# A change to a kernel

A Trainium2 kernel in Tile for eight cores. Each change is traced through the code before it is run; then its result is given, and at the end why.

## The inputs

From the reference program:

~~~python
kernel_name = 'mk_macaron_d1_jaxref_r8_b7d470'
_drawn_inputs = setup_float32
def setup_float32(seed: int=0):
    np.random.seed(seed)
    _w = jnp.asarray
    def _L0_attn_setup():
        import jax, jax.numpy as jnp
        import numpy as np
        B, T, C = (4, 512, 128)
        H = 16
        D = C // H
        W_SCALE = 0.02
        key = jax.random.key(0)
        ks = jax.random.split(key, 9)
        inp = {'x': jax.random.normal(ks[0], (B, T, C), dtype=jnp.float32)}
        for i, nm in enumerate(['q', 'k', 'v', 'o']):
            inp[f'W{nm}'] = jax.random.normal(ks[1 + i], (C, C), dtype=jnp.float32) * W_SCALE
            inp[f'b{nm}'] = jnp.zeros((C,), dtype=jnp.float32)
        return inp
    _L0_attn_in = _L0_attn_setup()
    def _L0_ffn_setup():
        import jax, jax.numpy as jnp
        import numpy as np
        E = 8
        K = 2
        CAP_FACTOR = 1.0
        key = jax.random.key(0)
        k0, k1, k2, k3 = jax.random.split(key, 4)
        B, S, M, H = (4, 256, 128, 512)
        x = jax.random.normal(k0, (B, S, M), jnp.float32)
        wg = jax.random.normal(k1, (M, E), jnp.float32) * 0.02
        w1 = jax.random.normal(k2, (E, M, H), jnp.float32) * 0.02
        b1 = jnp.zeros((E, H), jnp.float32)
        w2 = jax.random.normal(k3, (E, H, M), jnp.float32) * 0.02
        b2 = jnp.zeros((E, M), jnp.float32)
        return {'x': x, 'wg': wg, 'w1': w1, 'b1': b1, 'w2': w2, 'b2': b2}
    _L0_ffn_in = _L0_ffn_setup()
    _d = {'L0_attn_x': _L0_attn_in['x'], 'L0_attn_Wq': _L0_attn_in['Wq'], 'L0_attn_bq': _L0_attn_in['bq'], 'L0_attn_Wk': _L0_attn_in['Wk'], 'L0_attn_bk': _L0_attn_in['bk'], 'L0_attn_Wv': _L0_attn_in['Wv'], 'L0_attn_bv': _L0_attn_in['bv'], 'L0_attn_Wo': _L0_attn_in['Wo'], 'L0_attn_bo': _L0_attn_in['bo'], 'L0_ffn_wg': _L0_ffn_in['wg'], 'L0_ffn_w1': _L0_ffn_in['w1'], 'L0_ffn_b1': _L0_ffn_in['b1'], 'L0_ffn_w2': _L0_ffn_in['w2'], 'L0_ffn_b2': _L0_ffn_in['b2']}
    _x0 = _d['L0_attn_x']
    _d['L0_attn_x'] = jax.random.normal(jax.random.fold_in(jax.random.key(0), 1), (8, 512, 128), dtype=_x0.dtype)
    del _x0
    return _d
def setup_float32(seed=0):
    import zlib
    import numpy as np
    out = dict(_drawn_inputs(seed))
    spreads = {'L0_attn_bq': (0.0, 2.0),
     'L0_attn_bk': (0.0, 2.0),
     'L0_attn_bv': (0.0, 0.369),
     'L0_attn_bo': (0.0, 0.1),
     'L0_ffn_b1': (0.0, 0.381),
     'L0_ffn_b2': (0.0, 0.1)}
    factors = {'L0_attn_Wq': 37.826, 'L0_attn_Wk': 23.844, 'L0_attn_Wv': 8.0}
    for name, (base, spread) in spreads.items():
        noise = np.random.default_rng([zlib.crc32(name.encode()), seed]).standard_normal(out[name].shape)
        drawn = base * np.exp(spread * noise) if base else spread * noise
        out[name] = jnp.asarray(drawn.astype(out[name].dtype))
    for name, factor in factors.items():
        out[name] = (out[name] * factor).astype(out[name].dtype)
    return out
def setup_inputs():
    return {k: jnp.asarray(v).astype(jnp.bfloat16) for k, v in setup_float32(0).items()}
~~~

## The kernel

This version passes the check below.

~~~python
import ml_dtypes
import numpy as np
import concourse.bass as bass
from concourse import mybir
from concourse.kernels.custom_comms.mesh import tile_mesh_allgather_device
BF = mybir.dt.bfloat16
F32 = mybir.dt.float32
ALU = mybir.AluOpType
ACTF = mybir.ActivationFunctionType
AX = mybir.AxisListType
GROUPS = [list(range(8))]
CAP = 1024.0
def input_shard_spec():
    return {"L0_attn_x": (("core_a", "core_b", "hbm"), None, None)}
def bc(ap, axis, n):
    a = ap.unsqueeze(axis)
    shape = list(a.shape)
    shape[axis] = n
    return a.to_broadcast(shape)
def kernel(tc, ins, outs):
    nc = tc.nc
    x, out = ins["L0_attn_x"], outs[0]
    p = np.arange(128)
    ident = np.eye(128)
    lstr = (p[:, None] < p[None, :]).astype(np.float64)
    blk16 = ((p[:, None] // 8) == np.arange(16)[None, :]).astype(np.float64)
    bmask = ((p[:, None] // 8) == (p[None, :] // 8)).astype(np.float64)
    fold = np.eye(128)
    fold[127, :] = -1.0
    fold[:, 127] = 0.0
    ctab = nc.inline_tensor(
        np.concatenate([ident, fold, lstr, bmask, blk16], 1).astype(ml_dtypes.bfloat16), name="ctab"
    )
    lt = np.zeros((8, 8, 128), np.float32)
    for me in range(8):
        lt[me, :me, :] = 1.0
    ltab = nc.inline_tensor(lt.astype(ml_dtypes.bfloat16), name="ltab")
    with (
        tc.sbuf_pool(name="const", bufs=1) as cp,
        tc.sbuf_pool(name="work", bufs=1) as wp,
        tc.sbuf_pool(name="hp", bufs=6) as hp,
        tc.sbuf_pool(name="prp", bufs=4) as prp,
        tc.psum_pool(name="pu", bufs=4) as pu,
        tc.psum_pool(name="py", bufs=2) as py,
        tc.psum_pool(name="pm", bufs=2) as pm,
    ):
        x_bf = cp.tile([128, 4, 128], BF, name="x_bf")
        xr = x[:, :, :].rearrange("b (p j) c -> p (b j) c", p=128)
        ct = cp.tile([128, 528], BF, name="ct")
        wg = cp.tile([128, 8], BF, name="wg")
        w1r = cp.tile([128, 8, 512], BF, name="w1r")
        w1b = cp.tile([128, 8, 512], BF, name="w1b")
        w1 = cp.tile([128, 8, 512], BF, name="w1")
        w2 = cp.tile([128, 8, 4, 128], BF, name="w2")
        wraw = cp.tile([128, 4, 128], BF, name="wraw")
        w1v = ins["L0_ffn_w1"][:, :, :].rearrange("e c h -> c e h")
        w2v = ins["L0_ffn_w2"][:, :, :].rearrange("e (p k) c -> p e k c", k=4)
        nc.sync.dma_start(out=x_bf[:, 0:2, :], in_=xr[:, 0:2, :])
        nc.scalar.dma_start(out=x_bf[:, 2:4, :], in_=xr[:, 2:4, :])
        nc.sync.dma_start(out=ct[:], in_=ctab[:, :])
        nc.scalar.dma_start(out=wg[:], in_=ins["L0_ffn_wg"][:, :])
        nc.gpsimd.dma_start(out=w1[127:128, :, :], in_=ins["L0_ffn_b1"][:, :].unsqueeze(0))
        nc.scalar.preload_act_table_set("natural_log_exp_and_others")
        def load_w1b(e):
            src = ins["L0_ffn_w1"][e, 127, :].unsqueeze(0).to_broadcast([127, 512])
            nc.sync.dma_start(out=w1b[0:127, e, :], in_=src)
        def load_w1(a, b):
            nc.sync.dma_start(out=w1r[:, a:b, :], in_=w1v[:, a:b, :])
        load_w1(0, 1)
        load_w1(1, 2)
        idn, fld, lst, bm, b16 = ct[:, 0:128], ct[:, 128:256], ct[:, 256:384], ct[:, 384:512], ct[:, 512:528]
        pid = nc.gpsimd.partition_id()
        lme = cp.tile([128, 128], BF, name="lme")
        b2s = cp.tile([128, 128], BF, name="b2s")
        nc.vector.memset(lme[:], 0.0)
        nc.vector.memset(b2s[:], 0.0)
        nc.gpsimd.dma_start(out=lme[0:8, :], in_=ltab[bass.ds(pid, 1), :, :].rearrange("o r p -> (o r) p"))
        nc.gpsimd.dma_start(out=b2s[0:8, :], in_=ins["L0_ffn_b2"][:, :])
        load_w1(2, 3)
        load_w1b(2)
        load_w1(3, 4)
        nc.sync.dma_start(out=w2[:, 0:2, :, :], in_=w2v[:, 0:2, :, :])
        load_w1(4, 5)
        load_w1b(4)
        nc.sync.dma_start(out=w2[:, 2:3, :, :], in_=w2v[:, 2:3, :, :])
        bkv = cp.tile([128, 256], BF, name="bkv")
        bq2 = cp.tile([128, 128], BF, name="bq2")
        bo = cp.tile([128, 128], BF, name="bo")
        def bias_rows():
            for t in (bkv, bq2, bo):
                nc.gpsimd.memset(t[:], 0.0)
            nc.gpsimd.memset(bkv[0:2, 0:128], 1.0)
            nc.gpsimd.memset(bq2[0:2, :], 1.0)
            nc.sync.dma_start(out=bkv[0:1, 0:128], in_=ins["L0_attn_bk"][:].unsqueeze(0))
            nc.sync.dma_start(out=bkv[0:1, 128:256], in_=ins["L0_attn_bv"][:].unsqueeze(0))
            nc.sync.dma_start(out=bq2[0:1, :], in_=ins["L0_attn_bq"][:].unsqueeze(0))
            nc.sync.dma_start(out=bo[0:1, :], in_=ins["L0_attn_bo"][:].unsqueeze(0))
        def late_loads():
            nc.vector.memset(w1r[0:1, 5, 0:2], 0.0)
            load_w1(5, 6)
            load_w1b(5)
            nc.sync.dma_start(out=w2[:, 3:4, :, :], in_=w2v[:, 3:4, :, :])
            load_w1(6, 7)
            load_w1b(6)
            nc.sync.dma_start(out=w2[:, 4:5, :, :], in_=w2v[:, 4:5, :, :])
            load_w1(7, 8)
            load_w1b(7)
            nc.sync.dma_start(out=w2[:, 5:6, :, :], in_=w2v[:, 5:6, :, :])
            nc.sync.dma_start(out=w2[:, 6:8, :, :], in_=w2v[:, 6:8, :, :])
            for i, n in enumerate("qkvo"):
                nc.sync.dma_start(out=wraw[:, i, :], in_=ins["L0_attn_W" + n][:, :])
        junk = cp.tile([128, 512], BF, name="junk")
        nc.vector.memset(junk[:], 1.0)
        epsr = cp.tile([1, 8], BF, name="epsr")
        for e in range(8):
            nc.vector.memset(epsr[:, e : e + 1], -1e-7 * e)
        e127 = cp.tile([1, 128], BF, name="e127")
        nc.vector.memset(e127[:], 0.0)
        nc.vector.memset(e127[:, 127:128], 1.0)
        epst = cp.tile([128, 1], F32, name="epst")
        nc.vector.memset(epst[:], 1e-5)
        neg1 = cp.tile([128, 1], F32, name="neg1")
        nc.vector.memset(neg1[:], -1.0)
        H0, H1 = slice(0, 2), slice(2, 4)
        G3, Q2, Q3 = slice(0, 3), slice(2, 3), slice(3, 4)
        UNITS = [(js, e) for js in (H0, Q2, Q3) for e in range(8)]
        xnf = []
        for i in range(2):
            t = wp.tile([128, 4, 128], BF, name="xnf%d" % i)
            nc.vector.memset(t[:, :, 127:128], 1.0)
            xnf.append(t)
        class Norm:
            def __init__(self, xin, xn, tg, ncol):
                self.xin, self.xn, self.tg, self.ncol = xin, xn, tg, ncol
                self.st = wp.tile([128, 4, 6], F32, name="st" + tg)
                self.mv = wp.tile([128, 4, 2], F32, name="mv" + tg)
                self.lg = wp.tile([128, 4], F32, name="lg" + tg)
                self.rs = wp.tile([128, 4], F32, name="rs" + tg)
                self.xt = wp.tile([128, 4, 128], BF, name="xt" + tg)
            def moments(self, js, src=None):
                for j in range(js.start, js.stop):
                    nc.vector.bn_stats(self.st[:, j, :], self.xin[:, j, :] if src is None else src[:, j - js.start, :])
            def aggregate(self, js):
                for j in range(js.start, js.stop):
                    nc.vector.bn_aggr(self.mv[:, j, :], self.st[:, j, :])
            def scales(self, js):
                self.aggregate(js)
                self.log(js)
                self.power(js)
            def log(self, js):
                nc.scalar.activation(self.lg[:, js], self.mv[:, js, 1], ACTF.Ln, bias=epst[:])
            def power(self, js):
                nc.scalar.activation(self.rs[:, js], self.lg[:, js], ACTF.Exp, scale=-0.5)
            def stats(self, js, src=None):
                self.moments(js, src)
                self.scales(js)
            def normalise(self, js, src=None):
                for j in range(js.start, js.stop):
                    x_j = self.xin[:, j, 0 : self.ncol] if src is None else src[:, j - js.start, 0 : self.ncol]
                    nc.vector.tensor_scalar(
                        self.xn[:, j, 0 : self.ncol], x_j,
                        self.mv[:, j, 0:1], self.rs[:, j : j + 1], ALU.subtract, ALU.mult,
                    )
            def transpose(self, js, on_act=False):
                n = js.stop - js.start
                tp = pm.tile([128, n, 128], BF, name="tp", tag="m")
                for j in range(js.start, js.stop):
                    nc.tensor.transpose(tp[:, j - js.start, :], self.xn[:, j, :], idn)
                if on_act:
                    nc.scalar.activation(self.xt[:, js, :], tp[:], ACTF.Copy)
                else:
                    nc.vector.tensor_copy(self.xt[:, js, :], tp[:])
            def apply(self, js, on_act=False):
                self.normalise(js)
                self.transpose(js, on_act)
        class Ffn:
            def __init__(self, xin, nrm, tg, res, pooled):
                self.xin, self.xt, self.tg, self.res = xin, nrm.xt, tg, res
                self.w1k = w1[:].rearrange("c e (p k) -> c e k p", k=4)
                self.hs = {}
                self.pooled = pooled
                self.ys = {}
                self.mx = wp.tile([128, 4, 8], F32, name="mx" + tg)
                self.acc = wp.tile([128, 4, 128], F32, name="acc" + tg)
                self.lps = None
                self.every = wp.tile([128, 32], BF, name="every" + tg)
                self.Gb = wp.tile([128, 4, 128], BF, name="Gb" + tg)
                nc.gpsimd.memset(self.every[:], 0.0)
                nc.gpsimd.memset(self.Gb[:], 0.0)
            def logits(self, js, top=True):
                if self.lps is None:
                    self.lps = pm.tile([128, 4, 8], F32, name="lps" + self.tg, tag="m")
                for j in range(js.start, js.stop):
                    nc.tensor.matmul(self.lps[:, j, :], lhsT=self.xt[:, j, :], rhs=wgf[:, 0:8], start=True, stop=False)
                    nc.tensor.matmul(self.lps[:, j, :], lhsT=self.xt[:, j, :], rhs=wgf[:, 8:16], start=False, stop=True)
                if top:
                    self.top2(js)
            def top2(self, js):
                for j in range(js.start, js.stop):
                    nc.vector.max(self.mx[:, j, :], self.lps[:, j, :])
            def onehots(self):
                tg, mx = self.tg, self.mx
                M = wp.tile([128, 4, 2, 8], BF, name="M" + tg)
                self.M = M
                self.d = wp.tile([128, 4], F32, name="d" + tg)
                nc.vector.tensor_tensor(M[:], bc(self.lps[:], 2, 2), bc(mx[:, :, 0:2], 3, 8), ALU.is_equal)
                Mf = M[:].rearrange("p j k e -> p j (k e)")
                self.Mf = Mf
                nc.vector.tensor_tensor(self.d[:], mx[:, :, 1], mx[:, :, 0], ALU.subtract)
            def counts(self):
                tg, Mf = self.tg, self.Mf
                cps = pm.tile([128, 2, 16], F32, name="cps", tag="m")
                for i in range(2):
                    nc.tensor.matmul(cps[:], lhsT=junk[:, 0:128], rhs=Mf[:, 2 * i : 2 * i + 2, :], start=(i == 0), stop=(i == 1))
                cnt = wp.tile([1, 32], BF, name="cnt" + tg)
                nc.vector.tensor_copy(cnt[:], cps[0:1].rearrange("p i f -> p (i f)"))
                self.cnt = cnt
                every = self.every[0:8, :]
                with tc.collective(replica_groups=GROUPS, shared_outs=[every], sems=1) as cc:
                    (recv,) = cc.sems
                    inc = cc.remote_dma_broadcast_einops(
                        every, cnt[:], remote_sem=recv, repeat="R p f -> S (R p) f"
                    )
                    cc.wait_inc(recv, inc, acquire=[every])
            def ratio(self):
                tg, mx = self.tg, self.mx
                self.ex = wp.tile([128, 4], F32, name="ex" + tg)
                nc.scalar.activation(self.ex[:], self.d[:], ACTF.Exp)
            def weights(self):
                tg, d, ex = self.tg, self.d, self.ex
                g = wp.tile([128, 4, 2], F32, name="g" + tg)
                nc.vector.tensor_scalar(d[:], ex[:], 1.0, 2.0, ALU.add, ALU.mult)
                nc.vector.reciprocal(g[:, :, 0], d[:])
                nc.vector.tensor_tensor(g[:, :, 1], g[:, :, 0], ex[:], ALU.mult)
                self.MG = wp.tile([128, 4, 2, 8], F32, name="MG" + tg)
                nc.vector.tensor_tensor(self.MG[:], self.M[:], bc(g[:], 3, 8), ALU.mult)
            def positions(self):
                Mf = self.Mf
                self.pos = pm.tile([128, 4, 16], F32, name="pos", tag="m")
                for j in range(4):
                    nc.tensor.matmul(self.pos[:], lhsT=lst, rhs=bc(Mf[:, j, :], 1, 4), start=(j == 0), stop=False)
                for j in range(3):
                    nc.tensor.matmul(self.pos[:, j + 1 : 4, :], lhsT=idn, rhs=bc(Mf[:, j, :], 1, 3 - j), start=False, stop=False)
            def gates(self):
                tg, every, pos = self.tg, self.every, self.pos
                for i in range(2):
                    nc.tensor.matmul(pos[:], lhsT=lme[:], rhs=bc(every[:, 16 * i : 16 * i + 16], 1, 4), start=False, stop=False)
                    nc.tensor.matmul(
                        pos[:, :, 8:16], lhsT=junk[:, 0:128], rhs=bc(every[:, 16 * i : 16 * i + 8], 1, 4), start=False, stop=(i == 1)
                    )
                V = wp.tile([128, 4, 16], F32, name="V" + tg)
                nc.vector.scalar_tensor_tensor(
                    V[:], pos[:], CAP, self.MG[:].rearrange("p j k e -> p j (k e)"), ALU.is_lt, ALU.mult
                )
                self.G = wp.tile([128, 4, 8], F32, name="G" + tg)
                nc.vector.tensor_tensor(self.G[:], V[:, :, 0:8], V[:, :, 8:16], ALU.add)
                nc.vector.tensor_tensor(self.Gb[:, :, 0:8], V[:, :, 0:8], V[:, :, 8:16], ALU.add)
            def bias2a(self):
                gtp = pm.tile([128, 4, 128], F32, name="gtp", tag="m")
                for j in range(4):
                    nc.tensor.matmul(gtp[:, j, :], lhsT=self.Gb[:, j, :], rhs=idn, start=True, stop=True)
                self.gt = wp.tile([128, 4, 128], BF, name="gt" + self.tg)
                nc.scalar.activation(self.gt[:], gtp[:], ACTF.Copy)
            def bias2b(self):
                bps = pm.tile([128, 4, 128], F32, name="bps", tag="m")
                for j in range(4):
                    nc.tensor.matmul(bps[:, j, :], lhsT=self.gt[:, j, :], rhs=b2s[:], start=True, stop=True)
                nc.vector.tensor_tensor(self.acc[:, H0, :], bps[:, H0, :], self.acc[:, H0, :], ALU.add)
                nc.vector.tensor_tensor(self.acc[:, H1, :], bps[:, H1, :], self.xin[:, H1, :], ALU.add)
            def up(self, u, between=None):
                js, e = UNITS[u]
                n = js.stop - js.start
                h = hp.tile([128, 4, 128 * n], BF, name="h", tag="h")
                self.hs[u] = h
                rhs = self.xt[:, js, :].rearrange("c j t -> c (j t)")
                kk = 4 // n
                for a in range(n):
                    ps = pu.tile([128, kk, 128 * n], F32, name="ups", tag="u")
                    for k in range(kk):
                        nc.tensor.matmul(ps[:, k, :], lhsT=self.w1k[:, e, kk * a + k, :], rhs=rhs, start=True, stop=True)
                    nc.scalar.activation(h[:, kk * a : kk * a + kk, :], ps[:], ACTF.Relu)
                    if a == 0 and between is not None:
                        between()
            def down(self, u):
                js, e = UNITS[u]
                n = js.stop - js.start
                y = py.tile([128, n, 128], F32, name="y", tag="y")
                self.ys[u] = y
                for j in range(n):
                    for k in range(4):
                        nc.tensor.matmul(
                            y[:, j, :], lhsT=self.hs[u][:, k, 128 * j : 128 * j + 128], rhs=w2[:, e, k, :],
                            start=(k == 0), stop=(k == 3),
                        )
            def combine(self, u):
                js, e = UNITS[u]
                n = js.stop - js.start
                y = self.ys[u]
                if u not in self.pooled:
                    for i in range(n):
                        j = js.start + i
                        nc.vector.scalar_tensor_tensor(
                            (self.res if e == 7 else self.acc)[:, j, :], y[:, i, :], self.G[:, j, e : e + 1],
                            (self.xin if u == 0 else self.acc)[:, j, :], ALU.mult, ALU.add,
                        )
                else:
                    pr = prp.tile([128, n, 128], F32, name="pr", tag="pr")
                    nc.vector.tensor_tensor(pr[:], y[:], bc(self.G[:, js, e], 2, 128), ALU.mult)
                    nc.gpsimd.tensor_tensor(self.acc[:, js, :], self.acc[:, js, :], pr[:], ALU.add)
            def run(self, n0, nd, hook):
                done = 0
                def lower(upto):
                    nonlocal done
                    while done < 24 and done <= upto:
                        if done >= nd:
                            self.down(done)
                        if done == 2:
                            self.bias2b()
                        self.combine(done)
                        hook("down", done)
                        if done == 0:
                            self.bias2a()
                        done += 1
                self.gates()
                for u in range(n0, 24):
                    self.up(u)
                    hook("up", u)
                    lower(min(u - 2 if u < 9 or u > 21 else u - 3, done + 1))
                hook("last", 23)
                lower(23)
        ENG = {mybir.EngineType.SP, mybir.EngineType.PE, mybir.EngineType.Activation, mybir.EngineType.DVE}
        with tc.manual_schedule(engines=ENG):
            def keep_warm(n):
                warm = py.tile([128, 512], F32, name="warm", tag="y")
                for i in range(n):
                    nc.tensor.matmul(warm[:], lhsT=junk[:, 0:128], rhs=junk[:], start=True, stop=True)
            def tick_over(n):
                warm = py.tile([128, 512], F32, name="warm", tag="y")
                for i in range(n):
                    nc.tensor.matmul(warm[:, 0:128], lhsT=junk[:, 0:128], rhs=junk[:, 0:128], start=True, stop=True)
            keep_warm(6)
            n1 = Norm(x_bf, xnf[0], "1", 127)
            n1.stats(H0)
            n1.stats(H1)
            wgp = pu.tile([128, 8], F32, name="wgp", tag="u")
            nc.tensor.matmul(wgp[:], lhsT=e127[:], rhs=epsr[:], start=True, stop=False)
            nc.tensor.matmul(wgp[:], lhsT=fld, rhs=wg[:], start=False, stop=True)
            wgf = cp.tile([128, 16], BF, name="wgf")
            x1 = wp.tile([128, 4, 128], F32, name="x1")
            f1 = Ffn(x_bf, n1, "1", x1, (2, 3, 4, 5))
            def fold_w1(e, on_act, pool=pu, tag="u"):
                wps = pool.tile([128, 512], F32, name="wps", tag=tag)
                nc.tensor.matmul(wps[:], lhsT=fld, rhs=w1r[:, e, :], start=True, stop=True)
                if on_act:
                    nc.scalar.activation(w1[0:127, e, :], wps[0:127, :], ACTF.Copy)
                else:
                    nc.vector.tensor_copy(w1[0:127, e, :], wps[0:127, :])
            def sub_w1(e, eng):
                eng.tensor_tensor(w1[0:127, e, :], w1r[0:127, e, :], w1b[0:127, e, :], ALU.subtract)
            n1.normalise(H0)
            nc.vector.tensor_copy(wgf[:, 0:8], wgp[:])
            n1.normalise(H1)
            nc.vector.tensor_tensor(wgf[:, 8:16], wgp[:], wgf[:, 0:8], ALU.subtract)
            fold_w1(0, True)
            n1.transpose(H0)
            n1.transpose(H1)
            fold_w1(1, False)
            sub_w1(2, nc.gpsimd)
            f1.logits(H0, False)
            f1.up(0)
            f1.logits(H1, False)
            f1.top2(slice(0, 4))
            f1.onehots()
            late_loads()
            f1.up(1, f1.ratio)
            f1.counts()
            bias_rows()
            fold_w1(3, False, py, "y")
            sub_w1(4, nc.gpsimd)
            f1.weights()
            f1.positions()
            f1.up(2)
            f1.down(0)
            f1.down(1)
            xn2 = wp.tile([128, 4, 128], BF, name="xn2")
            n2 = Norm(x1, xn2, "2", 128)
            xt2 = n2.xt
            fq = wp.tile([128, 512], BF, name="fq")
            eq = wp.tile([128, 512], F32, name="eq")
            rq = wp.tile([128, 512], F32, name="rq")
            fk = wp.tile([128, 4, 128], BF, name="fk")
            ek = wp.tile([128, 4, 128], F32, name="ek")
            rk = wp.tile([128, 4, 128], F32, name="rk")
            vv = wp.tile([128, 4, 144], BF, name="vv")
            nc.gpsimd.memset(vv[:, :, 128:144], 1.0)
            wt = cp.tile([128, 4, 128], BF, name="wt")
            def prep_attn():
                wps = pm.tile([128, 4, 128], BF, name="wtp", tag="m")
                for i in range(4):
                    nc.tensor.transpose(wps[:, i, :], wraw[:, i, :], idn)
                nc.vector.tensor_copy(wt[:], wps[:])
            kq = {}
            def project(js):
                n = js.stop - js.start
                alone = n == 1
                if alone:
                    both = pu.tile([128, 2, 128], F32, name="kq", tag="u")
                    kp, qp = both[:, 0:1, :], both[:, 1:2, :]
                    vp = py.tile([128, 1, 128], F32, name="v", tag="y")[:]
                else:
                    kp, vp, qp = (pu.tile([128, n, 128], F32, name="kvq", tag="u")[:] for i in range(3))
                qf = qp.rearrange("c j t -> c (j t)")
                kq[js.start] = kp, vp, qf
                def bias(w, y):
                    for i in range(n):
                        nc.tensor.matmul(
                            y[:, i, :], lhsT=junk[:, 0:128], rhs=bkv[:, 128 * w - 128 : 128 * w], start=(i == 0), stop=False
                        )
                def rows(w, y, last=True):
                    for i in range(n):
                        nc.tensor.matmul(
                            y[:, i, :], lhsT=xt2[:, js.start + i, :], rhs=wt[:, w, :], start=False, stop=last and i == n - 1
                        )
                def bias_q():
                    nc.tensor.matmul(qf, lhsT=bq2[:], rhs=junk[:, 0 : 128 * n], start=not alone, stop=False)
                def rows_q():
                    nc.tensor.matmul(
                        qf, lhsT=wt[:, 0, :], rhs=xt2[:, js, :].rearrange("c j t -> c (j t)"), start=False, stop=True
                    )
                if alone:
                    bias(1, kp)
                    bias_q()
                    bias(2, vp)
                    yield
                    rows(1, kp, False)
                    rows_q()
                    rows(2, vp)
                else:
                    bias(1, kp)
                    rows(1, kp)
                    bias_q()
                    rows_q()
                    yield
                    bias(2, vp)
                    rows(2, vp)
                yield
            def phi_k1(js):
                kp, vp, qp = kq[js.start]
                nc.vector.tensor_scalar(rk[:, js, :], kp, 1.0, None, ALU.min)
            def phi_ke(js):
                nc.scalar.activation(ek[:, js, :], rk[:, js, :], ACTF.Exp, bias=neg1[:])
            def phi_k2(js):
                nc.vector.tensor_tensor(fk[:, js, :], ek[:, js, :], kq[js.start][0], ALU.max)
            def copy_v(js):
                nc.scalar.activation(vv[:, js, 0:128], kq[js.start][1], ACTF.Copy)
            def phi_q1(js):
                ts = slice(128 * js.start, 128 * js.stop)
                nc.vector.tensor_scalar(rq[:, ts], kq[js.start][2], 1.0, None, ALU.min)
            def phi_qe(js):
                ts = slice(128 * js.start, 128 * js.stop)
                nc.scalar.activation(eq[:, ts], rq[:, ts], ACTF.Exp, bias=neg1[:])
            def phi_q2(js):
                ts = slice(128 * js.start, 128 * js.stop)
                nc.vector.tensor_tensor(fq[:, ts], eq[:, ts], kq[js.start][2], ALU.max)
            spun = {}
            def spin(n):
                if "t" not in spun:
                    spun["t"] = pm.tile([128, 512], F32, name="spun", tag="m")
                for i in range(n):
                    nc.tensor.matmul(spun["t"][:, 0:128], lhsT=junk[:, 0:128], rhs=junk[:, 0:128], start=True, stop=True)
            x1h = wp.tile([128, 4, 128], BF, name="x1h")
            x1l = wp.tile([128, 4, 128], BF, name="x1l")
            def split(js):
                nc.gpsimd.tensor_copy(x1h[:, js, :], x1[:, js, :])
                nc.gpsimd.tensor_tensor(x1l[:, js, :], x1[:, js, :], x1h[:, js, :], ALU.subtract)
            T0, T1 = slice(0, 1), slice(1, 2)
            steps = {
                4: [prep_attn],
                7: [lambda: n2.moments(T0), lambda: split(H0)],
                8: [lambda: n2.moments(T1)],
                9: [lambda: n2.aggregate(H0), lambda: n2.log(H0)],
                10: [lambda: n2.power(H0)],
                11: [lambda: n2.normalise(T0)],
                12: [lambda: n2.normalise(T1)],
                13: [lambda: n2.transpose(H0)],
                15: [lambda: n2.moments(Q2), lambda: split(Q2)],
                16: [lambda: n2.aggregate(Q2), lambda: n2.log(Q2)],
                17: [lambda: n2.power(Q2)],
                18: [lambda: n2.normalise(Q2)],
                20: [lambda: n2.transpose(Q2)],
            }
            def hook1(what, u):
                if what == "up" and 3 <= u <= 5:
                    sub_w1(u + 2, nc.vector)
                if what == "down":
                    for step in steps.get(u, ()):
                        step()
            aps = {}
            def out_bias(js):
                aps[js.start] = py.tile([128, 2, 128], F32, name="aps", tag="y")
                y = aps[js.start][:]
                nc.tensor.matmul(y, lhsT=idn, rhs=x1h[:, js, :], start=True, stop=False)
                nc.tensor.matmul(y, lhsT=idn, rhs=x1l[:, js, :], start=False, stop=False)
                for i in range(2):
                    nc.tensor.matmul(y[:, i, :], lhsT=junk[:, 0:128], rhs=bo[:], start=False, stop=False)
            f1.run(3, 2, hook1)
            n2.moments(Q3)
            n2.scales(Q3)
            proj = project(G3)
            next(proj)
            phi_k1(G3)
            phi_ke(G3)
            next(proj)
            proj = project(Q3)
            next(proj)
            n2.normalise(Q3)
            n2.transpose(Q3, True)
            spin(6)
            split(Q3)
            phi_q1(G3)
            phi_qe(G3)
            phi_k2(G3)
            next(proj)
            out_bias(H0)
            copy_v(G3)
            phi_k1(Q3)
            phi_ke(Q3)
            phi_q1(Q3)
            copy_v(Q3)
            phi_k2(Q3)
            phi_qe(Q3)
            phi_q2(G3)
            spin(7)
            kv = pm.tile([128, 144], F32, name="kv", tag="m")
            for j in range(4):
                nc.tensor.matmul(kv[:], lhsT=fk[:, j, :], rhs=vv[:, j, :], start=(j == 0), stop=(j == 3))
            kvm = wp.tile([128, 144], BF, name="kvm")
            nc.vector.tensor_tensor(kvm[:], kv[:], ct[:, 384:528], ALU.mult)
            phi_q2(Q3)
            out_bias(H1)
            o = wp.tile([128, 4, 128], BF, name="o")
            den = wp.tile([128, 4, 16], F32, name="den")
            rden = wp.tile([128, 4, 16], F32, name="rden")
            lden = wp.tile([128, 4, 16], F32, name="lden")
            ot = wp.tile([128, 4, 128], BF, name="ot")
            x2 = wp.tile([128, 4, 128], F32, name="x2")
            n3 = Norm(x2, xnf[1], "3", 127)
            x3 = wp.tile([128, 4, 128], BF, name="x3")
            f2 = Ffn(x2, n3, "3", x3, ())
            nps = {}
            def numden(js):
                nps[js.start] = pu.tile([128, 2, 144], F32, name="nps", tag="u")
                for i in range(2):
                    j = js.start + i
                    nc.tensor.matmul(
                        nps[js.start][:, i, :], lhsT=fq[:, 128 * j : 128 * j + 128], rhs=kvm[:],
                        start=True, stop=True,
                    )
            def clamp(js):
                nc.vector.tensor_scalar(den[:, js, :], nps[js.start][:, :, 128:144], 1e-6, None, ALU.max)
            def invert(js):
                nc.vector.reciprocal(rden[:, js, :], den[:, js, :])
            def invert_by_log(js):
                nc.scalar.activation(lden[:, js, :], den[:, js, :], ACTF.Ln)
                nc.scalar.activation(rden[:, js, :], lden[:, js, :], ACTF.Exp, scale=-1.0)
            def divide(js):
                np_ = nps[js.start]
                nc.vector.tensor_tensor(
                    o[:, js, :].rearrange("p j (h e) -> p j h e", h=16),
                    np_[:, :, 0:128].rearrange("p j (h e) -> p j h e", h=16),
                    bc(rden[:, js, :], 3, 8),
                    ALU.mult,
                )
            def turn(js):
                otp = pm.tile([128, 2, 128], BF, name="otp", tag="m")
                for i in range(2):
                    nc.tensor.transpose(otp[:, i, :], o[:, js.start + i, :], idn)
                nc.scalar.activation(ot[:, js, :], otp[:], ACTF.Copy)
            def out_proj(js):
                for i in range(2):
                    nc.tensor.matmul(
                        aps[js.start][:, i, :], lhsT=ot[:, js.start + i, :], rhs=wt[:, 3, :], start=False, stop=(i == 1)
                    )
            def keep_x2(js):
                nc.vector.tensor_copy(x2[:, js, :], aps[js.start][:])
            numden(H0)
            numden(H1)
            clamp(H0)
            clamp(H1)
            invert(H0)
            invert_by_log(H1)
            divide(H0)
            spin(14)
            turn(H0)
            divide(H1)
            spin(4)
            turn(H1)
            spin(4)
            out_proj(H0)
            n3.stats(H0, aps[0])
            out_proj(H1)
            n3.stats(H1, aps[2])
            n3.normalise(H0, aps[0])
            spin(20)
            n3.transpose(H0, True)
            n3.normalise(H1, aps[2])
            n3.transpose(H1)
            f2.logits(H0, False)
            f2.up(0)
            f2.logits(H1, False)
            keep_x2(H0)
            f2.top2(slice(0, 4))
            f2.onehots()
            f2.up(1, f2.ratio)
            f2.counts()
            keep_x2(H1)
            f2.up(2)
            f2.weights()
            f2.positions()
            f2.down(0)
            f2.down(1)
            spun.clear()
            ov = out[:, :, :].rearrange("r (p j) c -> p r j c", p=128)
            def send(js):
                n = js.stop - js.start
                got = cp.tile([128, 8, 128 * n], BF, name="got%d" % js.start)
                tile_mesh_allgather_device(
                    tc, got[:], x3[:, js, :].rearrange("p j c -> p (j c)"), "R p f -> S p R f", replica_groups=GROUPS
                )
                nc.sync.dma_start(out=ov[:, :, js, :], in_=got[:].rearrange("p r (j c) -> p r j c", j=n))
            def hook2(what, u):
                if what == "down" and u == 7:
                    send(H0)
                if what == "down" and u == 15:
                    send(Q2)
            f2.run(3, 2, hook2)
            send(Q3)
~~~

## The check

Each version is built for the chip and then run in the instruction-level simulator with its race detector on. The run must end, and the outputs must be finite and agree with the reference within bounds. A version can fail by a data race, a semaphore race, a deadlock, NaN or inf, wrong values, a read of memory that it has not written, or a refusal by the build. The simulator fills memory that was never written with NaN and refuses most reads of bytes that still belong to an earlier tile. Tile gives a tile its slot at its first write; tiles of one tag take their slots in the order in which the code first writes them, while other ready work may be reordered; a deadlock over slots is found when the kernel is built.

## Change 1, to the kernel above

~~~diff
--- before.py
+++ after.py
@@ -45,7 +45,6 @@
         tc.psum_pool(name="pm", bufs=2) as pm,
     ):
         x_bf = cp.tile([128, 4, 128], BF, name="x_bf")
-        xr = x[:, :, :].rearrange("b (p j) c -> p (b j) c", p=128)
         ct = cp.tile([128, 528], BF, name="ct")
         wg = cp.tile([128, 8], BF, name="wg")
         w1r = cp.tile([128, 8, 512], BF, name="w1r")
@@ -55,8 +54,8 @@
         wraw = cp.tile([128, 4, 128], BF, name="wraw")
         w1v = ins["L0_ffn_w1"][:, :, :].rearrange("e c h -> c e h")
         w2v = ins["L0_ffn_w2"][:, :, :].rearrange("e (p k) c -> p e k c", k=4)
-        nc.sync.dma_start(out=x_bf[:, 0:2, :], in_=xr[:, 0:2, :])
-        nc.scalar.dma_start(out=x_bf[:, 2:4, :], in_=xr[:, 2:4, :])
+        nc.sync.dma_start(out=x_bf[:, 0:2, :], in_=x[:, 0:256, :].rearrange("b (p j) c -> p (b j) c", p=128))
+        nc.scalar.dma_start(out=x_bf[:, 2:4, :], in_=x[:, 256:512, :].rearrange("b (j p) c -> p (b j) c", p=128))
         nc.sync.dma_start(out=ct[:], in_=ctab[:, :])
         nc.scalar.dma_start(out=wg[:], in_=ins["L0_ffn_wg"][:, :])
         nc.gpsimd.dma_start(out=w1[127:128, :, :], in_=ins["L0_ffn_b1"][:, :].unsqueeze(0))
@@ -237,10 +236,13 @@
             def positions(self):
                 Mf = self.Mf
                 self.pos = pm.tile([128, 4, 16], F32, name="pos", tag="m")
-                for j in range(4):
-                    nc.tensor.matmul(self.pos[:], lhsT=lst, rhs=bc(Mf[:, j, :], 1, 4), start=(j == 0), stop=False)
-                for j in range(3):
-                    nc.tensor.matmul(self.pos[:, j + 1 : 4, :], lhsT=idn, rhs=bc(Mf[:, j, :], 1, 3 - j), start=False, stop=False)
+                every = junk[:, 0:128]
+                terms = [(lst, j, 0, 2) for j in range(2)] + [(idn, 0, 1, 2)]
+                terms += [(every, j, 2, 4) for j in range(2)] + [(lst, 2, 2, 3), (every, 2, 3, 4), (lst, 3, 3, 4)]
+                for i, (table, j, a, b) in enumerate(terms):
+                    nc.tensor.matmul(
+                        self.pos[:, a:b, :], lhsT=table, rhs=bc(Mf[:, j, :], 1, b - a), start=(i == 0), stop=False
+                    )
             def gates(self):
                 tg, every, pos = self.tg, self.every, self.pos
                 for i in range(2):
@@ -620,14 +622,29 @@
             f2.down(0)
             f2.down(1)
             spun.clear()
-            ov = out[:, :, :].rearrange("r (p j) c -> p r j c", p=128)
             def send(js):
-                n = js.stop - js.start
-                got = cp.tile([128, 8, 128 * n], BF, name="got%d" % js.start)
-                tile_mesh_allgather_device(
-                    tc, got[:], x3[:, js, :].rearrange("p j c -> p (j c)"), "R p f -> S p R f", replica_groups=GROUPS
-                )
-                nc.sync.dma_start(out=ov[:, :, js, :], in_=got[:].rearrange("p r (j c) -> p r j c", j=n))
+                if js == H0:
+                    got = cp.tile([128, 8, 256], BF, name="got0")
+                    tile_mesh_allgather_device(
+                        tc, got[:], x3[:, js, :].rearrange("p j c -> p (j c)"), "R p f -> S p R f", replica_groups=GROUPS
+                    )
+                    nc.sync.dma_start(
+                        out=out[:, 0:256, :].rearrange("r (p j) c -> p r (j c)", p=128), in_=got[:]
+                    )
+                else:
+                    got = cp.tile([128, 1024], BF, name="got%d" % js.start)
+                    with tc.collective(replica_groups=GROUPS, shared_outs=[got[:]], sems=1) as cc:
+                        (recv,) = cc.sems
+                        inc = cc.remote_dma_broadcast_einops(
+                            got[:], x3[:, js.start, :], remote_sem=recv,
+                            repeat="R (q k) c -> S (R q) (k c)", sizes={"q": 16, "k": 8},
+                        )
+                        cc.wait_inc(recv, inc, acquire=[got[:]])
+                    t = 128 * js.start
+                    nc.sync.dma_start(
+                        out=out[:, t : t + 128, :].rearrange("r (q k) c -> r q (k c)", k=8),
+                        in_=got[:].rearrange("(r q) f -> r q f", r=8),
+                    )
             def hook2(what, u):
                 if what == "down" and u == 7:
                     send(H0)
~~~

### Trace

1. The hunks, in order.
 - `xr` is removed. No other printed line uses it once both loads change.
 - The two loads of `x_bf` get new row orders, with the same tile slots 0:2 and 2:4.
 - `positions` accumulates into `self.pos` (tag "m", one bank) from a list of terms with output slices `a:b`.
 - `ov` goes. `send` keeps the mesh gather for `H0` with a new output view. For `Q2` and `Q3` it uses a collective into `got` [128, 1024] and a new store.

2. The loads. `x` on a core is [1, 512, 128]. For the first half, `"b (p j) c -> p (b j) c", p=128` over 256 rows gives j=2, so slot j of partition p holds token 2p+j. For the second, `"b (j p) c"` gives token 256+128(j-2)+p. Both views are [128, 2, 128], matching the destinations. The grouping `(b j)` has b of size 1, so its stride is irrelevant. Tokens 0..255 come from slots 0 and 1, 256..383 from slot 2 and 384..511 from slot 3. Every token is loaded exactly once.

3. Does anything else depend on token order? `moments`, `normalise` and the FFN work per token. `kv` sums `fk` times `vv` over all four j and all partitions, without a causal mask, so it does not change under a permutation. `numden` uses 128 columns per slot j, and `divide` and `turn` keep the slot. `cnt` sums all four slots in two groups. Only `positions` and the final stores carry order.

4. The terms by hand.
 - i=0: (lst, 0, 0, 2).
 - i=1: (lst, 1, 0, 2).
 - i=2: (idn, 0, 1, 2).
 - i=3, 4: (ones, 0 and 1, 2, 4).
 - i=5: (lst, 2, 2, 3).
 - i=6: (ones, 2, 3, 4).
 - i=7: (lst, 3, 3, 4).

 Token 2p in slot 0 must count both slots at p'<p, which i=0 and 1 do. Token 2p+1 also needs slot 0 at p, which i=2 adds. Slot 2 needs all of slots 0 and 1, plus slot 2 at p'<p: i=3, 4, 5. Slot 3 needs all of slots 0, 1, 2, plus p'<p of its own: i=3, 4, 6, 7. `lst` is p<p' as lhsT, hence strict. The count is exact for the new order.

5. Shapes: `bc(Mf[:, j, :], 1, b - a)` is [128, b-a, 16], equal to `self.pos[:, a:b, :]`, including b-a=1 at i=2. The local `every` is `junk[:, 0:128]`, set by `nc.vector.memset(junk[:], 1.0)` long before. It does not shadow `self.every`, which `gates` reads separately.

6. Is slot 2:4 left with stale bits, since `start=(i == 0)` covers only slots 0:2? The Trainium skill on PSUM says that the first matmul of a group clears the written-bits of the whole 2 KiB bank over the quadrants it writes. The output has 128 partitions, so all four quadrants are cleared. `pos` is 256 bytes inside one bank, and live tiles do not share it. At i=3 the bits of slots 2:4 (columns 32..63) are clear, so the write overwrites; i=4 through 7 add. For slots 0:2, i=0 sets the bits, and i=1 and 2 add. `gates` then adds to all 64 columns, every bit being set, and closes with `stop=(i == 1)`. PE instructions are in the manual schedule, and matmuls on that engine complete in program order. No second start comes into that bank between them. The concern is closed by the bank-wide clear.

7. The cross-core offsets are unchanged: `lme` selects ranks below this one and `junk` adds the first-choice totals. Global order is rank·512+t, matching a flattened batch. `CAP` compares as before.

8. `send(H0)`: `js == H0` compares slices by value, so slice(0,2) is true, and Q2 and Q3 are false. `got0` is [128, 8, 256]. The output view `"r (p j) c -> p r (j c)"` gives [128, 8, 256] with element (j c) at row 2p+j. That agrees with step 2; j and c are contiguous in DRAM.

9. `send(Q2)`: js.start is 2, and the source is `x3[:, 2, :]`, [128, 128]. With q=16 and k=8, source row p=8q+k goes to partition 16R+q, columns 128k+c. The destination has 8·16=128 partitions and 8·128=1024 columns, which is exactly `got`. Does the split of partitions on the source put a partition step in a later dim? In flat order `(q k) c` and `q (k c)` run identically. The source can therefore be walked as 128 partitions of 128 elements, and the destination as 16 partitions of 1024, each stepping partitions only in dim 0. How the helper emits this is not printed. Rank R writes partitions 16R..16R+15, disjoint from the other ranks.

10. Ordering: `x3` slot 2 is written by the combine of unit 15 (e=7), and the hook runs after it; slot 3 after unit 23. The remote write and the local store are separated by `cc.wait_inc(recv, inc, acquire=[got[:]])`, the form `counts` uses with `sems=1`. Each `got` has its own name, so no buffer is reused by a later send. All 128 partitions are filled by eight ranks before the store reads them. Bytes per partition are 2048, as before.

11. The store: DRAM is `"r (q k) c -> r q (k c)"`, [8, 16, 1024], where row t+8q+k holds columns 128k+c. It pairs with partition 16r+q, so the values agree. The SBUF view `"(r q) f -> r q f"` has steps of 16 and 1 partitions. The Trainium skill on DMA warns that a later dim stepping whole partitions is mis-addressed on silicon, its example being `(k p) f -> p k f`. Here the two dims are nested in order, 16·8 then 1·16, and fold into one run of 128 partitions with step 1, unlike that example. Whether the builder folds them is not printed. A flat reading in the simulator gives the right bytes as well. This remains a residual risk, not a shown fault.

12. Weighing: the order arithmetic, the partial start and the collective's wait all close. The riskiest new access is the store from `got` split as `(r q)`, supported by its in-order fold to 128 partitions; the reshaping remote DMA comes next. No printed line leads to a failure, so the forecast is that the version passes, with some doubt over the unseen lowering of those two transfers.

Verdict before the run: it passes the check (chance of passing: 77 in 100).

### Result

The version read memory that it had not written, or went out of bounds.

~~~text
concourse.bass_interp.WorkerFailure: Worker process crashed during simulation: 1 (exit code 1), 3 (exit code 1), 4 (exit code 1), 8 (exit code 1)
Worker 1 raised ValueError: got2_1296: access pattern [[16384, 8], [1, 16384]] at element offset 0, with 2-byte elements, spans bytes [0, 32768) of each partition, counted from the tensor's first byte there, but the tensor's bytes there are [0, 2048). On trn2 a run past the end does not wrap into the next partition: it lands on whatever is allocated after the tensor in the same one. Keep the access inside the tensor, or allocate one tensor that covers the whole range
(The other workers' errors are in this exception's `raised`, and on stderr.)
~~~

## Trying a fix

The message refuses an access to `got2`, the [128, 1024] bf16 tile of `send(Q2)`, which has 2048 bytes per partition. The view `got[:].rearrange("(r q) f -> r q f", r=8)` has steps 16·1024, 1024 and 1 with counts 8, 16 and 1024. Its last two dims merge into [1, 16384], giving the printed [[16384, 8], [1, 16384]]: 8 partitions, each with a run of 32768 bytes. Step 11 of the trace named this hazard but expected r and q to fold into 128 partitions. The new store in the `else` arm set it off. A repair must step partitions in dim 0 alone and keep the later dims within the tile's row. In `out`, r steps 65536 elements and q steps 1024, so they form no single dim. One store per rank, over 16 partitions, keeps the collective's layout and serves `Q3` too.

~~~diff
--- before.py
+++ after.py
@@ -642,8 +642,9 @@
                         cc.wait_inc(recv, inc, acquire=[got[:]])
                     t = 128 * js.start
-                    nc.sync.dma_start(
-                        out=out[:, t : t + 128, :].rearrange("r (q k) c -> r q (k c)", k=8),
-                        in_=got[:].rearrange("(r q) f -> r q f", r=8),
-                    )
+                    for r in range(8):
+                        nc.sync.dma_start(
+                            out=out[r, t : t + 128, :].rearrange("(q k) c -> q (k c)", k=8),
+                            in_=got[16 * r : 16 * r + 16, :],
+                        )
             def hook2(what, u):
                 if what == "down" and u == 7:
~~~

Each source is now 16 partitions of 1024 elements, with dim 0 stepping one row, and each destination has the same shape. The eight ranks cover all 128 partitions and write disjoint rows of `out`. The store reads `got` after the receive count, so the push likely ran before the message. Its reshaping source view remains the main risk, as wrong values there would have stayed hidden; seven more DMAs per send are a small one. Chance of passing: 85 in 100.

The patched version passed the check.

The run confirms that stores of 16 partitions each close the fault and that the order arithmetic and the broadcast agree with the reference within bounds; the patched version was not run on a chip. It cures the fault and adds no wait to the kernel's code. It gives up the single store for `Q2` and for `Q3`, each now eight DMAs. How the reshaping broadcast is lowered stays unshown.

## Why change 1 failed

The rule that decides comes from the Trainium skill on DMA: the partitions of an SBUF operand come from dim 0 alone, and every later dim runs along the same partition. A chip would be harmed too, since the store would put bytes lying after `got` into the output. Before the change, `got[:].rearrange("p r (j c) -> p r j c", j=n)` kept p in dim 0 and r free inside the row.

The trace in hindsight. Step 11 went wrong. It named the right line and the right rule, then let the line go because the two dims "fold into one run of 128 partitions with step 1, unlike that example". The view as written has r outermost, and its q is a non-leading dim that steps a whole row. That is the case the rule names, whatever the nesting order.

"A flat reading in the simulator gives the right bytes as well" was also false: the simulator refused the access. Step 12 leaned on the same fold, and its "No printed line leads to a failure" is false, since the printed store does.

Step 9 says that the broadcast can be walked with partitions stepped only in dim 0, and rightly adds that its lowering is not printed. The patched version keeps that broadcast and passes, which supports its values but does not show its steps. The term list of step 4 and the bank-wide clear of step 6 hold, and the patched version keeps those lines.

To carry over. When a DMA's SBUF side is a view such as `(r q) f -> r q f`, write out its steps in elements and require that only dim 0 steps partitions and that the later dims stay within the tile's row. Do not count on a fold of the leading dims to save it.
